# A change to a kernel

A Trainium2 kernel in raw Bass. Each change is traced through the code before it is run; then its result is given, and at the end why.

## The inputs

From the reference program:

~~~python
kernel_name = 'mk_seq_postln_d1_jaxref_r8_26aad3'
_drawn_inputs = setup_inputs
def setup_inputs(seed: int=0):
    np.random.seed(seed)
    _w = jnp.asarray
    def _L0_attn_setup():
        import jax, jax.numpy as jnp
        import numpy as np
        import math
        NUM_HEADS = 8
        D_HEAD = 128
        DEPTH = 1
        LAMBDA_INIT = 0.8 - 0.6 * math.exp(-0.3 * DEPTH)
        EPS = 1e-05
        key = jax.random.key(seed)
        ks = jax.random.split(key, 10)
        B, N, D = (2, 256, 128)
        s = 0.02
        return {'X': jax.random.normal(ks[0], (B, N, D), jnp.float32), 'Wq': jax.random.normal(ks[1], (2 * D_HEAD * NUM_HEADS, D), jnp.float32) * s, 'Wk': jax.random.normal(ks[2], (2 * D_HEAD * NUM_HEADS, D), jnp.float32) * s, 'Wv': jax.random.normal(ks[3], (2 * D_HEAD * NUM_HEADS, D), jnp.float32) * s, 'Wo': jax.random.normal(ks[4], (D, 2 * D_HEAD * NUM_HEADS), jnp.float32) * s, 'lambda_q1': jax.random.normal(ks[5], (NUM_HEADS, D_HEAD), jnp.float32) * 0.1, 'lambda_k1': jax.random.normal(ks[6], (NUM_HEADS, D_HEAD), jnp.float32) * 0.1, 'lambda_q2': jax.random.normal(ks[7], (NUM_HEADS, D_HEAD), jnp.float32) * 0.1, 'lambda_k2': jax.random.normal(ks[8], (NUM_HEADS, D_HEAD), jnp.float32) * 0.1, 'rms_scale': jnp.ones((2 * D_HEAD,), jnp.float32)}
    _L0_attn_in = _L0_attn_setup()
    def _L0_ffn_setup():
        import jax, jax.numpy as jnp
        import numpy as np
        NUM_EXPERTS = 8
        EXPERT_CAPACITY = 2.0
        key = jax.random.key(seed)
        k1, k2, k3, k4 = jax.random.split(key, 4)
        B, T, C, H, E = (4, 512, 128, 512, NUM_EXPERTS)
        x = jax.random.normal(k1, (B, T, C), jnp.float32)
        gate_w = jax.random.normal(k2, (C, E), jnp.float32) * 0.02
        w1 = jax.random.normal(k3, (E, C, H), jnp.float32) * 0.02
        w2 = jax.random.normal(k4, (E, H, C), jnp.float32) * 0.02
        return {'x': x, 'gate_w': gate_w, 'w1': w1, 'w2': w2}
    _L0_ffn_in = _L0_ffn_setup()
    _d = {'L0_attn_X': _L0_attn_in['X'], 'L0_attn_Wq': _L0_attn_in['Wq'], 'L0_attn_Wk': _L0_attn_in['Wk'], 'L0_attn_Wv': _L0_attn_in['Wv'], 'L0_attn_Wo': _L0_attn_in['Wo'], 'L0_attn_lambda_q1': _L0_attn_in['lambda_q1'], 'L0_attn_lambda_k1': _L0_attn_in['lambda_k1'], 'L0_attn_lambda_q2': _L0_attn_in['lambda_q2'], 'L0_attn_lambda_k2': _L0_attn_in['lambda_k2'], 'L0_attn_rms_scale': _L0_attn_in['rms_scale'], 'L0_ffn_gate_w': _L0_ffn_in['gate_w'], 'L0_ffn_w1': _L0_ffn_in['w1'], 'L0_ffn_w2': _L0_ffn_in['w2']}
    _x0 = _d['L0_attn_X']
    _d['L0_attn_X'] = jax.random.normal(jax.random.fold_in(jax.random.key(seed), 1), (2, 1024, 128), dtype=_x0.dtype)
    del _x0
    return _d
def setup_inputs(seed=0):
    import zlib
    import numpy as np
    out = dict(_drawn_inputs(seed))
    spreads = {'L0_attn_rms_scale': (1.0, 0.2)}
    factors = {'L0_attn_lambda_k2': 3.025, 'L0_ffn_gate_w': 5.373, 'L0_ffn_w1': 4.805, 'L0_ffn_w2': 4.739}
    for name, (base, spread) in spreads.items():
        noise = np.random.default_rng([zlib.crc32(name.encode()), seed]).standard_normal(out[name].shape)
        drawn = base * np.exp(spread * noise) if base else spread * noise
        out[name] = jnp.asarray(drawn.astype(out[name].dtype))
    for name, factor in factors.items():
        out[name] = (out[name] * factor).astype(out[name].dtype)
    return out
~~~

## The kernel

This version passes the check below. Parts that the changes do not touch are left out, as marked.

~~~python
import concourse.bass as bass
from concourse import mybir
from contextlib import ExitStack
import math
F32 = mybir.dt.float32
F32R = mybir.dt.float32r
I32 = mybir.dt.int32
ALU = mybir.AluOpType
ACT = mybir.ActivationFunctionType
AX = mybir.AxisListType
def need(eng, sem, value):
    if isinstance(value, int) and value <= 0:
        return
    eng.wait_ge(sem, value)
def build(nc, X, Wq, Wk, Wv, Wo, lq1, lk1, lq2, lk2, rms_scale, gate_w, w1, w2, out):
    B, N, D = X.shape
    H, DH = lq1.shape
    DV = 2 * DH
    E = gate_w.shape[1]
    F = w1.shape[2]
    P = 128
    QT = N // P
    KT = N // P
    TPH = B * QT
    GT = 4
    GPH = TPH // GT
    NC = 512
    NCH = N // NC
    CAP = int(2.0 * N / E)
    LAMBDA_INIT = 0.8 - 0.6 * math.exp(-0.3)
    SCALE = 1.0 / math.sqrt(DH)
# ... lines 32 to 37 stand in the diff
    LEVELS = 30 // LB
    LAG_T = 1
    LAG_U = 6
    LAG_O = 10
    LAG_Y = 11
# ... lines 43 to 45 left out
    with ctx:
        def sb(name, shape, dt=F32):
            return ctx.enter_context(nc.sbuf_tensor(name, shape, dt))
        def ps(name, shape, dt=F32):
            return ctx.enter_context(nc.psum_tensor(name, shape, dt))
        def sem(name):
            return ctx.enter_context(nc.semaphore(name))
        xres = sb("xres", [P, TPH, D])
        xk_hi = sb("xk_hi", [P, TPH, D], F32R)
        xk_lo = sb("xk_lo", [P, TPH, D], F32R)
        xt_hi = sb("xt_hi", [P, B * N], F32R)
        xt_lo = sb("xt_lo", [P, B * N], F32R)
        q_hi = sb("q_hi", [P, B, 2, N], F32R)
        q_lo = sb("q_lo", [P, B, 2, N], F32R)
        prob = sb("prob", [P, 2, 2, N])
        attn = sb("attn", [P, 2, N])
        at32 = sb("at32", [P, 2, N])
        at_hi = sb("at_hi", [P, 2, KT, NC], F32R)
        at_lo = sb("at_lo", [P, 2, KT, NC], F32R)
        u_hi = sb("u_hi", [P, NC], F32R)
        u_lo = sb("u_lo", [P, NC], F32R)
# ... lines 67 to 75 left out
        ww_hi = sb("ww_hi", [P, WWN], F32R)
        ww_lo = sb("ww_lo", [P, WWN], F32R)
        rms_c = sb("rms_c", [P, 2])
        rms_raw = sb("rms_raw", [P, 2])
        ident = sb("ident", [P, P])
# ... lines 81 to 89 left out
        psum1 = sb("psum1", [P, TPH])
# ... lines 91 to 93 left out
        osq = sb("osq", [P, 2, DV])
        ssq = sb("ssq", [P, 2])
        es1 = sb("es1", [P, 2])
        s1sq = sb("s1sq", [P, TPH])
        eps_c = sb("eps_c", [P, 1])
# ... lines 99 to 119 stand in the diff
        pr = sb("pr", [P, QT, R])
        pst = sb("pst", [P, 3, TPH])
        p_rows = weights[0:R, 0:N]
        rows = weights[:, N:2 * N]
        tie, cum = prob[:, 1, 0, :], prob[:, 1, 1, :]
        sel = sb("sel", [R, P])
        grp = sb("grp", [P, P])
        base = sb("base", [P, 1], I32)
        cand = sb("cand", [P, 1], I32)
        jcur = sb("jcur", [P, 1], I32)
        step = sb("step", [P, 1], I32)
        pw = sb("pw", [P, 1])
        cnt = sb("cnt", [P, 1])
        hit = sb("hit", [P, 1])
# ... lines 134 to 139 stand in the diff
        o_ps = ps("o_ps", [P, NC])
        x_in = [sem(f"x_in{b}") for b in range(B)]
        qk_in, vo_in, lam_in_s, rms_in = sem("qk_in"), sem("vo_in"), sem("lam_in_s"), sem("rms_in")
        const_ready = sem("const_ready")
        xt_ready, xt_hi_done, xt_split = sem("xt_ready"), sem("xt_hi_done"), sem("xt_split")
        xk_hi_done, xk_split = sem("xk_hi_done"), sem("xk_split")
        lam_prod, lam_sum, lam_exp, lam_diag, lam_ps = (
            sem("lam_prod"), sem("lam_sum"), sem("lam_exp"), sem("lam_diag"), sem("lam_ps"))
        lam_ready, lam_head, rms_ready = sem("lam_ready"), sem("lam_head"), sem("rms_ready")
        m_ready, m_hi_done, m_split = sem("m_ready"), sem("m_hi_done"), sem("m_split")
        q_ready, q_hi_done, q_split = sem("q_ready"), sem("q_hi_done"), sem("q_split")
        wt_ready, wt_hi_done, wt_split = sem("wt_ready"), sem("wt_hi_done"), sem("wt_split")
        wp_ready, wp_hi_done, wp_split, ww_installed = (
            sem("wp_ready"), sem("wp_hi_done"), sem("wp_split"), sem("ww_installed"))
        scores_ready, negmax_ready, prob_ready = sem("scores_ready"), sem("negmax_ready"), sem("prob_ready")
        rs2_ready, coef_ready, attn_ready = sem("rs2_ready"), sem("coef_ready"), sem("attn_ready")
        t_ready, t_copied, at_hi_done, at_split = sem("t_ready"), sem("t_copied"), sem("at_hi_done"), sem("at_split")
        u_ready, u_hi_done, u_split = sem("u_ready"), sem("u_hi_done"), sem("u_split")
        s1sq_ready = sem("s1sq_ready")
        o_ready, ssq_ready, es1_ready, var_ready, fac_ready, y_added = (
            sem("o_ready"), sem("ssq_ready"), sem("es1_ready"), sem("var_ready"), sem("fac_ready"), sem("y_added"))
        out_done = sem("out_done")
# ... lines 162 to 183 stand in the diff
        def exists(h, r, first):
            return not (first and r < 0)
        block = ctx.enter_context(nc.Block())
        def heads(eng, slot):
            for i in range(TPH):
                slot(0, i, True, False, False)
            with eng.Fori(1, H - 1) as h:
                for i in range(TPH):
                    slot(h, i, False, False, False)
            for i in range(TPH):
                slot(H - 1, i, False, True, False)
            for i in range(TPH, TPH + LAG_Y):
# ... lines 196 to 205 stand in the diff
                sp.dma_start(xres[:, b * QT:(b + 1) * QT, :],
                             X[b].rearrange("(t p) d -> p t d", p=P)).then_inc(x_in[b], 16)
            wq_v = Wq.rearrange("(h m e) d -> h e m d", m=2, e=P)
# ... lines 209 to 211 left out
            def load_qk(h):
                sp.dma_start(wq_s[:, :, :], wq_v[bass.ds(h, 1)].rearrange("a e m d -> (a e) m d")).then_inc(qk_in, 16)
                sp.dma_start(wk_s[:, :, :], wk_v[bass.ds(h, 1)].rearrange("a e m d -> (a e) m d")).then_inc(qk_in, 16)
# ... lines 215 to 221 left out
            with nc.allow_non_contiguous_dma(reason="256 numbers, once"):
                sp.dma_start(rms_raw[:, :], rms_scale.rearrange("(m e) -> e m", e=P)).then_inc(rms_in, 16)
            with sp.Fori(1, H) as h:
                sp.wait_ge(m_ready, h)
                load_qk(h)
                sp.wait_ge(wp_ready, h)
                load_vo(h)
            sp.dma_start(gate_s[:, :], gate_w).then_inc(gate_in, 16)
            w2_v = w2.rearrange("e (f p) c -> e p f c", p=P)
            def load_w1(e):
                sp.dma_start(w1_raw, w1[bass.ds(e, 1)].rearrange("a c f -> (a c) f")).then_inc(w1_in, 16)
# ... lines 233 to 258 stand in the diff
                             x1[:, b * QT:(b + 1) * QT, :]).then_inc(out_done, 16)
            sp.wait_ge(out_done, 16 * B)
        @block.gpsimd
        def _(pool):
            pool.memset(ident[:, :], 0.0).then_inc(const_ready, 1)
            pool.memset(ones[:, :], 1.0).then_inc(const_ready, 1)
            pool.memset(neg_half[:, :], -0.5).then_inc(const_ready, 1)
            pool.memset(eps_c[:, :], EPS * DV).then_inc(const_ready, 1)
            pool.wait_ge(const_ready, 4)
            pool.affine_select(out=ident[:, :], in_=ident[:, :], compare_op=ALU.not_equal, fill=1.0, base=0,
                               pattern=[[-1, P]], channel_multiplier=1).then_inc(const_ready, 1)
# ... lines 270 to 274 left out
            def slot(h, i, first, last, tail):
                t = TPH * h + i
                r = i - LAG_O
                if exists(h, r, first) and r < TPH:
                    tt, par = t - LAG_O, r % 2
# ... lines 280 to 292 left out
                if exists(h, r, first) and r < TPH:
                    tt, par, g = t - LAG_T, r % 2, (r // GT) % 2
# ... lines 295 to 301 left out
                    src = at32[:, par, :].rearrange("p (k q) -> p k q", q=P)
# ... lines 303 to 316 left out
            pool.memset(grp[:, :], 1.0).then_inc(sel_ready, 1)
            pool.memset(base[:, :], 0).then_inc(sel_ready, 1)
            pool.memset(pw[:, :], float(2 ** (LB * (LEVELS - 1)))).then_inc(sel_ready, 1)
            pool.iota(jcur[:, :], pattern=[[0, 1]], base=0, channel_multiplier=1).then_inc(sel_ready, 1)
            for n, (buf, pat, mult) in enumerate((
                    (sel[:, :], [[1, P]], -REP),
                    (grp[:, :].rearrange("p (g j) -> p g j", j=REP), [[-REP, R], [0, REP]], 1))):
                pool.wait_ge(sel_ready, 5 + 2 * n)
                pool.affine_select(out=buf, in_=buf, compare_op=ALU.is_ge, fill=0.0, base=0, pattern=pat,
                                   channel_multiplier=mult).then_inc(sel_ready, 1)
# ... lines 327 to 348 stand in the diff
        @block.scalar
        def _(act):
            for b in range(B):
                act.wait_ge(xt_ready, b + 1)
                act.activation(xt_hi[:, b * N:(b + 1) * N], ring[b][:, :], ACT.Copy).then_inc(xt_hi_done, 1)
            def q_round(h, which, maps=(0, 1)):
                for m in maps:
                    b = 1 if which == "b" else 0
                    for c in range(NCH):
                        cols = slice(c * NC, (c + 1) * NC)
# ... lines 359 to 363 left out
            def slot(h, i, first, last, tail):
# ... lines 365 to 388 left out
                if exists(h, r, first) and r < TPH:
                    tt = t - LAG_T
# ... lines 391 to 395 left out
                if exists(h, r, first) and r < TPH:
                    tt, par = t - LAG_O, r % 2
                    act.wait_ge(o_ready, tt + 1)
                    need(act, var_ready, tt - 1)
                    need(act, ssq_ready, tt - 1)
                    act.activation(osq[:, par, :], o_ps[:, 0:DV], ACT.Square,
                                   accum_out=ssq[:, par:par + 1]).then_inc(ssq_ready, 1)
            heads(act, slot)
            def ln_squares(n):
                b = n % B
                act.wait_ge(ln_cent, n + 1)
                act.activation(sq[:, b * QT:(b + 1) * QT, :], x1[:, b * QT:(b + 1) * QT, :],
                               ACT.Square).then_inc(ln_sq, 1)
# ... lines 409 to 432 stand in the diff
                act.activation(x1[:, b * QT:(b + 1) * QT, :], ring[b][:, :].rearrange("p (t d) -> p t d", d=D),
                               ACT.Copy).then_inc(back_copied, 1)
            for n in range(B, 2 * B):
                ln_squares(n)
        @block.vector
        def _(dve):
            for b in range(B):
                dve.wait_ge(x_in[b], 16)
                s = slice(b * QT, (b + 1) * QT)
                dve.tensor_copy(xk_hi[:, s, :], xres[:, s, :]).then_inc(xk_hi_done, 1)
# ... lines 443 to 447 left out
            def m_parts(h):
                dve.wait_ge(m_ready, h + 1)
                src = ring[0][:, 0:2 * D].rearrange("p (m d) -> p m d", m=2)
# ... lines 451 to 454 left out
            def q_parts(h, which, maps=(0, 1)):
                for m in maps:
                    b = 1 if which == "b" else 0
                    for c in range(NCH):
                        cols = slice(c * NC, (c + 1) * NC)
# ... lines 460 to 571 left out
            def layer_norm_end(n):
                s = slice((n % B) * QT, (n % B + 1) * QT)
                dve.wait_ge(ln_fac, n + 1)
                dve.scalar_tensor_tensor(out=x1[:, s, :], in0=x1[:, s, :], scalar=math.sqrt(D),
                                         in1=stat[:, 2, s].unsqueeze(2).broadcast_to([P, QT, D]),
                                         op0=ALU.mult, op1=ALU.mult).then_inc(ln_done, 1)
            def norms(n0):
# ... lines 579 to 582 left out
                for n in range(n0, n0 + B):
                    layer_norm_sums(n)
                for n in range(n0, n0 + B):
# ... lines 586 to 603 stand in the diff
                return a.unsqueeze(2).broadcast_to([P, TPH, E])
            dve.wait_ge(gate_ready, 1)
            dve.tensor_reduce(pst[:, 0, :], lg, axis=AX.X, op=ALU.max).then_inc(gate_step, 1)
            dve.wait_ge(gate_step, 1)
            dve.tensor_tensor(pv, lg, over_e(pst[:, 0, :]), ALU.subtract).then_inc(gate_step, 1)
# ... lines 609 to 612 left out
            dve.wait_ge(gate_step, 4)
            dve.tensor_tensor(pv, pv, over_e(pst[:, 2, :]), ALU.mult).then_inc(gate_step, 1)
            dve.wait_ge(prows_ready, 1)
# ... lines 616 to 622 stand in the diff
            with dve.Fori(0, LEVELS) as lv:
                dve.wait_ge(next_ready, 1 + 3 * lv)
                dve.tensor_tensor(cand[:, :], base[:, :], jcur[:, :], ALU.bitwise_or).then_inc(cand_ready, 1)
                dve.wait_ge(cand_ready, lv + 1)
                dve.tensor_scalar(tie, rows, cand[:, :].bitcast(F32), None, ALU.is_ge, ALU.add,
                                  accum_out=cnt[:, :]).then_inc(cnt_ready, 1)
                dve.tensor_scalar(jcur[:, :], jcur[:, :], LB, None,
                                  ALU.logical_shift_right).then_inc(next_ready, 1)
# ... lines 631 to 638 left out
            dve.wait_ge(next_ready, 1 + 3 * LEVELS)
            thr = base[:, :].bitcast(F32)
            dve.tensor_scalar(tie, rows, thr, None, ALU.is_gt, ALU.add, accum_out=cnt_gt[:, :]).then_inc(tie_step, 1)
            dve.wait_ge(tie_step, 1)
            dve.tensor_scalar(free_n[:, :], cnt_gt[:, :], -1.0, float(CAP), ALU.mult, ALU.add).then_inc(tie_step, 1)
            dve.tensor_scalar(tie, rows, thr, None, ALU.is_equal).then_inc(tie_step, 1)
            dve.wait_ge(tie_step, 3)
            dve.tensor_tensor_scan(cum, tie, tie, 0.0, ALU.add, ALU.max).then_inc(tie_step, 1)
            dve.wait_ge(tie_step, 4)
# ... lines 648 to 687 stand in the diff
        def _(pe):
            pe.wait_ge(const_ready, 5)
            for b in range(B):
                pe.wait_ge(x_in[b], 16)
                for j in range(QT):
                    last_t = pe.transpose(ring[b][:, j * P:(j + 1) * P], xres[:, b * QT + j, :], ident[:, :])
                last_t.then_inc(xt_ready, 1)
            def three(dst, a_hi, a_lo, b_hi, b_lo, start=True, stop=True):
                pe.matmul(dst, a_hi, b_hi, start=start, stop=False)
                pe.matmul(dst, a_hi, b_lo, start=False, stop=False)
                return pe.matmul(dst, a_lo, b_hi, start=False, stop=stop)
# ... lines 699 to 704 left out
            def q_product(h, which, maps=(0, 1)):
                b = 1 if which == "b" else 0
                for m in maps:
                    for c in range(NCH):
                        cols = slice(b * N + c * NC, b * N + (c + 1) * NC)
# ... lines 710 to 720 left out
            def slot(h, i, first, last, tail):
                t = TPH * h + i
                if not tail:
                    b, qt = i // QT, i % QT
                    q = slice(qt * P, (qt + 1) * P)
                    for m in range(2):
# ... lines 727 to 737 left out
                        for c in range(NCH):
# ... lines 739 to 742 left out
                            cols = slice(b * N + c * NC, b * N + (c + 1) * NC)
# ... lines 744 to 747 left out
                if exists(h, r, first) and r < TPH:
                    tt = t - LAG_T
                    pe.wait_ge(attn_ready, tt + 1)
                    need(pe, t_copied, tt)
                    for k in range(KT):
                        last_t = pe.transpose(t_ps[:, k * P:(k + 1) * P], attn[:, r % 2, k * P:(k + 1) * P],
# ... lines 754 to 777 left out
                if put_in[2]:
                    for m in range(2):
                        last_w = pe.matmul(ring[0][:, 0:D], wv_s[:, m, :], wot_s[:, m, :],
                                           start=(m == 0), stop=(m == 1))
# ... lines 782 to 787 stand in the diff
                if put_in[0]:
                    q_product(h, "b", (1,))
                if put_in[1]:
                    q_product(h + 1, "a", (1,))
                if put_in[2]:
                    pe.wait_ge(vo_in, 32 * (h + 1))
                    for m in range(2):
                        pe.transpose(ring[1][:, m * P:(m + 1) * P], wv_s[:, m, :], ident[:, :])
                    for m in range(2):
# ... lines 797 to 813 stand in the diff
                for j in range(QT):
                    last_t = pe.transpose(ring[b][:, j * P:(j + 1) * P], x1[:, b * QT + j, :], ident[:, :])
                last_t.then_inc(x1t_ready, 1)
            pe.wait_ge(gate_in, 16)
            pe.wait_ge(x1t_copied, B)
# ... lines 819 to 825 stand in the diff
            for j in range(QT):
                last_p = pe.transpose(t_ps[0:R, j * P:(j + 1) * P], pr[:, j, :], ident[:, :])
            last_p.then_inc(prows_ready, 1)
            pe.wait_ge(prows_copied, 1)
            pe.wait_ge(sel_ready, 9)
            for c in range(NCH):
                last_r = pe.matmul(t_ps[:, c * NC:(c + 1) * NC], sel[:, :], p_rows[:, c * NC:(c + 1) * NC],
                                   start=True, stop=True)
            last_r.then_inc(rows_ready, 1)
# ... lines 835 to 873 stand in the diff
                last_t.then_inc(back_ready, 1)
_INS = ["L0_attn_X", "L0_attn_Wq", "L0_attn_Wk", "L0_attn_Wv", "L0_attn_Wo", "L0_attn_lambda_q1",
# ... lines 876 to 892 left out
~~~

## The check

Each version is built for the chip and then run in the instruction-level simulator with its race detector on. The run must end, and the outputs must be finite and agree with the reference within bounds. A version can fail by a data race, a semaphore race, a deadlock, NaN or inf, wrong values, a read of memory that it has not written, or a refusal by the build. The simulator fills memory that was never written with NaN and refuses most reads of bytes that still belong to an earlier tile.

## Change 1, to the kernel above

~~~diff
--- before.py
+++ after.py
@@ -32,6 +32,9 @@
     EPS = 1e-5
     WWN = DV + D
     FT = F // P
+    CT = CAP // P
+    SL = B * CAP
+    assert CAP % P == 0 and SL == NC
     R = B * E
     REP = P // R
     LB = REP.bit_length() - 1
@@ -99,21 +102,32 @@
         var_o = sb("var_o", [P, 2])
         fac = sb("fac", [P, 2])
         x1 = xres
-        x1t = prob[:, 0].rearrange("p m n -> p (m n)")
-        acc_t = prob[:, 1].rearrange("p m n -> p (m n)")
+        acc_t = prob[:, 0].rearrange("p m n -> p (m n)")
         sq = attn[:, :, :].rearrange("p a n -> p (a n)").rearrange("p (t d) -> p t d", d=D)
-        gelu = attn
+        x1_hi, x1_lo = xk_hi, xk_lo
         w1_raw = at32[:, 0, 0:F]
         w2_raw = at32[:, 0, F:2 * F]
-        prod = at32[:, 1, :]
-        w1_hi = xk_hi[:, 0:FT, :]
-        w1_lo = xk_lo[:, 0:FT, :]
-        w2_hi = xk_hi[:, FT:2 * FT, :]
-        w2_lo = xk_lo[:, FT:2 * FT, :]
-        g_hi = at_hi[:, :, :, :].rearrange("p b (f c) n -> p b f c n", c=NCH)
-        g_lo = at_lo[:, :, :, :].rearrange("p b (f c) n -> p b f c n", c=NCH)
+        w1_hi, w2_hi = (xt_hi[:, n * F:(n + 1) * F].rearrange("p (f c) -> p f c", c=P) for n in range(2))
+        w1_lo, w2_lo = (xt_lo[:, n * F:(n + 1) * F].rearrange("p (f c) -> p f c", c=P) for n in range(2))
+        gat = at_hi[:, 0].rearrange("p k n -> p (k n)").rearrange("p (b t s) -> p b t s", b=B, s=CAP)
+        sca = at_lo[:, 0].rearrange("p k n -> p (k n)").rearrange("p (b s t) -> p b s t", b=B, t=N)
+        xs_hi, xs_lo = u_hi, u_lo
+        gelu = attn[:, :, :].rearrange("p a (c n) -> p (a c) n", n=SL)
+        g_hi = q_hi[:, 0].rearrange("p m (c n) -> p (m c) n", n=SL)
+        g_lo = q_lo[:, 0].rearrange("p m (c n) -> p (m c) n", n=SL)
+        yt = osq[:, :, :].rearrange("p a n -> p (a n)")
+        y_hi = q_hi[:, 1, 0, 0:SL].rearrange("p (s d) -> p s d", d=D)
+        y_lo = q_lo[:, 1, 0, 0:SL].rearrange("p (s d) -> p s d", d=D)
+        prod = at32[:, 1, :].rearrange("p (a n) -> p a n", n=NC)
         weights = sb("weights", [P, B * N])
-        tick = sb("tick", [P, B, FT])
+        slot_of = prob[:, 1].rearrange("p m n -> p (m n)")
+        slot_row = sb("slot_row", [P, CAP])
+        slot_col = sb("slot_col", [P, CT])
+        slot_row_i = sb("slot_row_i", [P, CAP], I32)
+        slot_col_i = sb("slot_col_i", [P, CT], I32)
+        slot_tok = sb("slot_tok", [P, QT, R])
+        slot_e = sb("slot_e", [P, QT, B])
+        tick = sb("tick", [P, B])
         gate_s = sb("gate_s", [D, E])
         stat = sb("stat", [P, 4, TPH])
         ln_eps = sb("ln_eps", [P, TPH])
@@ -134,6 +148,7 @@
         cnt_gt = sb("cnt_gt", [P, 1])
         free_n = sb("free_n", [P, 1])
         w_dram = nc.dram_tensor("w_dram", (R, N), F32).ap()
+        slot_dram = nc.dram_tensor("slot_dram", (R, N), F32).ap()
         ring = [ps("ring_a", [P, N]), ps("ring_b", [P, N])]
         t_ps = ps("t_ps", [P, N])
         u_ps = ps("u_ps", [P, NC])
@@ -162,22 +177,28 @@
         eps_ready, ln_sum, ln_mean, ln_cent, ln_sq, ln_ssq, ln_var, ln_fac, ln_done = (
             sem("eps_ready"), sem("ln_sum"), sem("ln_mean"), sem("ln_cent"), sem("ln_sq"), sem("ln_ssq"),
             sem("ln_var"), sem("ln_fac"), sem("ln_done"))
-        gate_in, x1t_ready, x1t_copied, x1t_hi_done, x1t_split, acc_ready = (
-            sem("gate_in"), sem("x1t_ready"), sem("x1t_copied"), sem("x1t_hi_done"), sem("x1t_split"),
-            sem("acc_ready"))
+        gate_in, x1t_ready, x1t_copied, x1_hi_done, x1_split = (
+            sem("gate_in"), sem("x1t_ready"), sem("x1t_copied"), sem("x1_hi_done"), sem("x1_split"))
         gate_ready, gate_step, gate_exp, prows_ready, prows_copied, rows_ready, rows_copied = (
             sem("gate_ready"), sem("gate_step"), sem("gate_exp"), sem("prows_ready"), sem("prows_copied"),
             sem("rows_ready"), sem("rows_copied"))
         sel_ready, base_ready, cand_ready, cnt_ready, hit_ready, votes_ready, step_ready = (
             sem("sel_ready"), sem("base_ready"), sem("cand_ready"), sem("cnt_ready"), sem("hit_ready"),
             sem("votes_ready"), sem("step_ready"))
-        next_ready, tie_step, w_stored, w_in = (
-            sem("next_ready"), sem("tie_step"), sem("w_stored"), [sem("w_in0"), sem("w_in1")])
+        next_ready, tie_step, w_stored, slots_stored = (
+            sem("next_ready"), sem("tie_step"), sem("w_stored"), sem("slots_stored"))
+        w_in, slots_in = [sem(f"w_in{b}") for b in range(B)], [sem(f"slots_in{b}") for b in range(B)]
+        slot_tok_ready, slot_tok_copied, slot_e_ready, gat_ready, sca_ready = (
+            sem("slot_tok_ready"), sem("slot_tok_copied"), sem("slot_e_ready"), sem("gat_ready"),
+            sem("sca_ready"))
         w1_in, w2_in, w1_hi_done, w1_split, w2_hi_done, w2_split = (
             sem("w1_in"), sem("w2_in"), sem("w1_hi_done"), sem("w1_split"), sem("w2_hi_done"), sem("w2_split"))
-        up_ready, gelu_ready, g_hi_done, g_split, down_ready, prod_ready, acc_added = (
-            sem("up_ready"), sem("gelu_ready"), sem("g_hi_done"), sem("g_split"), sem("down_ready"),
-            sem("prod_ready"), sem("acc_added"))
+        xs_ready, xs_hi_done, xs_lo_done, up_ready, gelu_ready, g_hi_done, g_split = (
+            sem("xs_ready"), sem("xs_hi_done"), sem("xs_lo_done"), sem("up_ready"), sem("gelu_ready"),
+            sem("g_hi_done"), sem("g_split"))
+        down_ready, yt_copied, y_ready, y_hi_done, y_split, out_ready, prod_ready, acc_added = (
+            sem("down_ready"), sem("yt_copied"), sem("y_ready"), sem("y_hi_done"), sem("y_split"),
+            sem("out_ready"), sem("prod_ready"), sem("acc_added"))
         back_ready, back_copied, ticked = sem("back_ready"), sem("back_copied"), sem("ticked")
         def q_index(h, which, m):
             return 4 * h + (2 if which == "b" else 0) + m
@@ -196,10 +217,13 @@
                 slot(H - 1, i, False, True, True)
         def experts(eng, step_of):
             step_of(0, True, False)
-            with eng.Fori(1, E - 1) as e:
+            step_of(1, False, False)
+            with eng.Fori(2, E - 1) as e:
                 step_of(e, False, False)
             step_of(E - 1, False, False)
             step_of(E, False, True)
+        def is_at(e, n):
+            return isinstance(e, int) and e == n
         @block.sync
         def _(sp):
             for b in range(B):
@@ -233,26 +257,50 @@
             def load_w2(e):
                 sp.dma_start(w2_raw.rearrange("p (f c) -> p f c", f=FT),
                              w2_v[bass.ds(e, 1)].rearrange("a p f c -> (a p) f c")).then_inc(w2_in, 16)
-            def load_weights(e, b):
-                src = w_dram.rearrange("(b e) n -> b e n", b=B)[b][bass.ds(e, 1), :]
-                sp.dma_start(weights[:, b * N:(b + 1) * N],
-                             src.rearrange("a n -> (a n)").partition_broadcast(P)).then_inc(w_in[b], 16)
+            def load_row(dst, rows_d, e, b, came):
+                src = rows_d.rearrange("(b e) n -> b e n", b=B)[b][bass.ds(e, 1), :]
+                sp.dma_start(dst[:, b * N:(b + 1) * N],
+                             src.rearrange("a n -> (a n)").partition_broadcast(P)).then_inc(came[b], 16)
             sp.wait_ge(at_split, H * TPH)
             load_w1(0)
             load_w2(0)
-            sp.wait_ge(tie_step, 7)
+            sp.wait_ge(rows_copied, 1)
             sp.dma_start(w_dram, rows[0:P:REP, :]).then_inc(w_stored, 16)
+            sp.wait_ge(tie_step, 8)
+            sp.dma_start(slot_dram, cum[0:P:REP, :]).then_inc(slots_stored, 16)
+            sp.wait_ge(slots_stored, 16)
+            sp.wait_ge(slot_tok_ready, 1)
+            for b in range(B):
+                load_row(slot_of, slot_dram, 0, b, slots_in)
             sp.wait_ge(w_stored, 16)
             for b in range(B):
-                load_weights(0, b)
-            with sp.Fori(0, E - 1) as e:
-                sp.wait_ge(w1_split, e + 1)
-                load_w1(e + 1)
-                sp.wait_ge(w2_split, e + 1)
-                load_w2(e + 1)
+                load_row(weights, w_dram, 0, b, w_in)
+            def next_w1(e):
+                sp.wait_ge(w1_split, e)
+                load_w1(e)
+            def next_w2(e):
+                sp.wait_ge(w2_split, e)
+                load_w2(e)
+            def next_slots(e):
                 for b in range(B):
-                    sp.wait_ge(prod_ready, 2 * e + b + 1)
-                    load_weights(e + 1, b)
+                    sp.wait_ge(sca_ready, 2 * (e - 1) + b + 1)
+                    load_row(slot_of, slot_dram, e, b, slots_in)
+            def next_weights(e):
+                for b in range(B):
+                    sp.wait_ge(prod_ready, NCH * (B * (e - 1) + b + 1))
+                    load_row(weights, w_dram, e, b, w_in)
+            for e in (1, 2):
+                next_w1(e)
+                next_w2(e)
+            next_slots(1)
+            with sp.Fori(1, E - 2) as e:
+                next_w1(e + 2)
+                next_weights(e)
+                next_w2(e + 2)
+                next_slots(e + 1)
+            next_weights(E - 2)
+            next_slots(E - 1)
+            next_weights(E - 1)
             for b in range(B):
                 sp.wait_ge(ln_done, B + b + 1)
                 sp.dma_start(out[b].rearrange("(t p) d -> p t d", p=P),
@@ -327,22 +375,37 @@
                 pool.wait_ge(sel_ready, 6 + 2 * n)
                 pool.affine_select(out=buf, in_=buf, compare_op=ALU.is_ge, fill=0.0, base=REP - 1,
                                    pattern=[[-a, c] for a, c in pat], channel_multiplier=-mult).then_inc(sel_ready, 1)
+            pool.iota(slot_row_i[:, :], pattern=[[1, CAP]], base=1, channel_multiplier=0).then_inc(sel_ready, 1)
+            pool.iota(slot_col_i[:, :], pattern=[[P, CT]], base=1, channel_multiplier=1).then_inc(sel_ready, 1)
             for n in range(B):
                 ln_factors(n)
-            def g_round(e, b):
-                for f in range(FT):
-                    n = 2 * FT * e + FT * b + f
-                    pool.wait_ge(gelu_ready, n + 1)
-                    if f == 0:
-                        need(pool, down_ready, 2 * (e - 1) + b + 1)
-                    pool.tensor_tensor(tick[:, b, f:f + 1], eps_c[:, 0:1], eps_c[:, 0:1],
-                                       ALU.mult).then_inc(ticked, 1)
-                    pool.tensor_scalar(g_hi[:, b, f, :, :], gelu[:, f % 2, :].rearrange("p (c n) -> p c n", c=NCH),
-                                       1.0, 0.0, ALU.mult, ALU.add).then_inc(g_hi_done, 1)
+            for b in range(B):
+                s = slice(b * QT, (b + 1) * QT)
+                pool.wait_ge(x1_hi_done, b + 1)
+                pool.tensor_tensor(x1_lo[:, s, :], x1[:, s, :], x1_hi[:, s, :].bitcast(F32),
+                                   ALU.subtract).then_inc(x1_split, 1)
+            def add_out(e):
+                for k in range(B * NCH):
+                    n = B * NCH * e + k
+                    pool.wait_ge(prod_ready, n + 1)
+                    c = slice(k * NC, (k + 1) * NC)
+                    pool.tensor_tensor(acc_t[:, c], acc_t[:, c], prod[:, k % 2, :], ALU.add).then_inc(acc_added, 1)
+            def scatter_ones(e):
+                for b in range(B):
+                    pool.wait_ge(slots_in[b], 16 * (e + 1))
+                    need(pool, out_ready, B * NCH * (e - 1) + NCH * (b + 1))
+                    pool.tensor_tensor(tick[:, b:b + 1], eps_c[:, 0:1], eps_c[:, 0:1], ALU.mult).then_inc(ticked, 1)
+                    for j in range(CT):
+                        last_c = pool.tensor_scalar(sca[:, b, j, :], slot_of[:, b * N:(b + 1) * N],
+                                                    slot_col[:, j:j + 1], None, ALU.is_equal)
+                    last_c.then_inc(sca_ready, 1)
             def ffn(e, first, tail):
+                if not first:
+                    add_out(e - 1)
+                else:
+                    pool.wait_ge(slot_tok_copied, 3)
                 if not tail:
-                    for b in range(B):
-                        g_round(e, b)
+                    scatter_ones(e)
             experts(pool, ffn)
             for n in range(B, 2 * B):
                 ln_factors(n)
@@ -409,24 +472,50 @@
             for n in range(B):
                 ln_squares(n)
             for b in range(B):
-                c = slice(b * N, (b + 1) * N)
                 act.wait_ge(x1t_ready, b + 1)
-                act.activation(x1t[:, c], ring[b][:, :], ACT.Copy).then_inc(x1t_copied, 1)
-                act.activation(xt_hi[:, c], ring[b][:, :], ACT.Copy).then_inc(x1t_hi_done, 1)
+                act.activation(acc_t[:, b * N:(b + 1) * N], ring[b][:, :], ACT.Copy).then_inc(x1t_copied, 1)
+            for b in range(B):
+                s = slice(b * QT, (b + 1) * QT)
+                act.activation(x1_hi[:, s, :], x1[:, s, :], ACT.Copy).then_inc(x1_hi_done, 1)
             act.wait_ge(gate_step, 2)
             act.activation(pr[:, :, :], pr[:, :, :], ACT.Exp).then_inc(gate_exp, 1)
-            act.wait_ge(x1t_copied, B)
-            act.wait_ge(tie_step, 7)
-            act.activation(acc_t, x1t, ACT.Copy).then_inc(acc_ready, 1)
+            def w_round(raw, hi, came, used, hi_done, e):
+                act.wait_ge(came, 16 * (e + 1))
+                if not is_at(e, 0):
+                    act.wait_ge(*used)
+                act.activation(hi, raw.rearrange("p (f c) -> p f c", c=P), ACT.Copy).then_inc(hi_done, 1)
+            def xs_round(e):
+                act.wait_ge(xs_ready, 2 * (e + 1) - 1)
+                if not is_at(e, 0):
+                    act.wait_ge(up_ready, FT * e)
+                act.activation(xs_hi[:, :], u_ps[:, :], ACT.Copy).then_inc(xs_hi_done, 1)
+            w_round(w1_raw, w1_hi, w1_in, None, w1_hi_done, 0)
+            w_round(w2_raw, w2_hi, w2_in, None, w2_hi_done, 0)
+            xs_round(0)
             def ffn(e, first, tail):
                 if tail:
                     return
-                for b in range(B):
-                    for f in range(FT):
-                        n = 2 * FT * e + FT * b + f
-                        act.wait_ge(up_ready, n + 1)
-                        need(act, g_split, n - 1)
-                        act.activation(gelu[:, f % 2, :], ring[f % 2][:, :], ACT.Gelu).then_inc(gelu_ready, 1)
+                for f in range(FT):
+                    n = FT * e + f
+                    act.wait_ge(up_ready, n + 1)
+                    need(act, g_split, n - FT + 1)
+                    act.activation(gelu[:, f, :], ring[0][:, (f % 2) * SL:(f % 2 + 1) * SL],
+                                   ACT.Gelu).then_inc(gelu_ready, 1)
+                    act.wait_ge(gelu_ready, n + 1)
+                    need(act, down_ready, e)
+                    act.activation(g_hi[:, f, :], gelu[:, f, :], ACT.Copy).then_inc(g_hi_done, 1)
+                if not is_at(e, E - 1):
+                    w_round(w1_raw, w1_hi, w1_in, (up_ready, FT * (e + 1)), w1_hi_done, e + 1)
+                    xs_round(e + 1)
+                act.wait_ge(down_ready, e + 1)
+                need(act, y_ready, e)
+                act.activation(yt, t_ps[:, 0:SL], ACT.Copy).then_inc(yt_copied, 1)
+                if not is_at(e, E - 1):
+                    w_round(w2_raw, w2_hi, w2_in, (down_ready, e + 1), w2_hi_done, e + 1)
+                act.wait_ge(y_ready, e + 1)
+                need(act, out_ready, B * NCH * e)
+                act.activation(y_hi, t_ps[:, NC:NC + SL].rearrange("p (s d) -> p s d", d=D),
+                               ACT.Copy).then_inc(y_hi_done, 1)
             experts(act, ffn)
             for b in range(B):
                 act.wait_ge(back_ready, b + 1)
@@ -586,18 +675,10 @@
                     layer_norm_end(n)
             dve.wait_ge(y_added, H * TPH)
             norms(0)
-            def w_parts(raw, hi, lo, came, hi_done, split, e):
-                v = raw.rearrange("p (f c) -> p f c", c=P)
-                dve.wait_ge(came, 16 * (e + 1))
-                dve.tensor_copy(hi, v).then_inc(hi_done, 1)
+            def w_lower(raw, hi, lo, hi_done, split, e):
                 dve.wait_ge(hi_done, e + 1)
-                dve.tensor_tensor(lo, v, hi.bitcast(F32), ALU.subtract).then_inc(split, 1)
-            w_parts(w1_raw, w1_hi, w1_lo, w1_in, w1_hi_done, w1_split, 0)
-            for b in range(B):
-                c = slice(b * N, (b + 1) * N)
-                dve.wait_ge(x1t_hi_done, b + 1)
-                dve.tensor_tensor(xt_lo[:, c], ring[b][:, :], xt_hi[:, c].bitcast(F32),
-                                  ALU.subtract).then_inc(x1t_split, 1)
+                dve.tensor_tensor(lo, raw.rearrange("p (f c) -> p f c", c=P), hi.bitcast(F32),
+                                  ALU.subtract).then_inc(split, 1)
             lg = o_ps[:, 0:QT * R].rearrange("p (t b e) -> p (t b) e", b=B, e=E)
             pv = pr[:, :, :].rearrange("p t (b e) -> p (t b) e", e=E)
             def over_e(a):
@@ -616,7 +697,9 @@
             dve.tensor_copy(p_rows, t_ps[0:R, :]).then_inc(prows_copied, 1)
             dve.wait_ge(rows_ready, 1)
             dve.tensor_copy(rows, t_ps[:, :]).then_inc(rows_copied, 1)
-            dve.wait_ge(sel_ready, 9)
+            dve.wait_ge(sel_ready, 11)
+            dve.tensor_copy(slot_row[:, :], slot_row_i[:, :]).then_inc(slot_tok_copied, 1)
+            dve.tensor_copy(slot_col[:, :], slot_col_i[:, :]).then_inc(slot_tok_copied, 1)
             dve.tensor_scalar(jcur[:, :], jcur[:, :], REP - 1, LB * (LEVELS - 1), ALU.bitwise_and,
                               ALU.logical_shift_left).then_inc(next_ready, 1)
             dve.wait_ge(rows_copied, 1)
@@ -648,40 +731,67 @@
             dve.scalar_tensor_tensor(out=tie, in0=cum, scalar=free_n[:, :], in1=tie, op0=ALU.is_gt,
                                      op1=ALU.mult).then_inc(tie_step, 1)
             dve.wait_ge(tie_step, 5)
-            dve.scalar_tensor_tensor(out=cum, in0=rows, scalar=thr, in1=tie, op0=ALU.is_ge,
+            dve.scalar_tensor_tensor(out=tie, in0=rows, scalar=thr, in1=tie, op0=ALU.is_ge,
                                      op1=ALU.subtract).then_inc(tie_step, 1)
             dve.wait_ge(tie_step, 6)
-            dve.tensor_tensor(rows, rows, cum, ALU.mult).then_inc(tie_step, 1)
-            def g_rest(e, b):
-                for f in range(FT):
-                    n = 2 * FT * e + FT * b + f
-                    dve.wait_ge(g_hi_done, n + 1)
-                    dve.tensor_tensor(g_lo[:, b, f, :, :], gelu[:, f % 2, :].rearrange("p (c n) -> p c n", c=NCH),
-                                      g_hi[:, b, f, :, :].bitcast(F32), ALU.subtract).then_inc(g_split, 1)
-            def add_unit(e, b):
-                u = 2 * e + b
-                c = slice(b * N, (b + 1) * N)
-                dve.wait_ge(w_in[b], 16 * (e + 1))
-                dve.wait_ge(down_ready, u + 1)
-                need(dve, acc_added, u)
-                dve.tensor_tensor(prod, t_ps[:, :], weights[:, c], ALU.mult).then_inc(prod_ready, 1)
-                dve.wait_ge(prod_ready, u + 1)
-                if b == 0 and isinstance(e, int) and e == 0:
-                    dve.wait_ge(acc_ready, 1)
-                dve.tensor_tensor(acc_t[:, c], acc_t[:, c], prod, ALU.add).then_inc(acc_added, 1)
+            dve.tensor_tensor_scan(cum, tie, tie, 0.0, ALU.add, ALU.max).then_inc(tie_step, 1)
+            dve.wait_ge(tie_step, 7)
+            dve.tensor_tensor(cum, cum, tie, ALU.mult).then_inc(tie_step, 1)
+            def gather_ones(e):
+                if not is_at(e, 0):
+                    dve.wait_ge(xs_ready, 2 * e)
+                need(dve, gat_ready, 2 * e)
+                dve.tensor_copy(slot_e[:, :, :].rearrange("p t (b a) -> p t b a", a=1),
+                                slot_tok[:, :, :].rearrange("p t (b e) -> p t b e", e=E)[:, :, :, bass.ds(e, 1)]
+                                ).then_inc(slot_e_ready, 1)
+                dve.wait_ge(slot_e_ready, e + 1)
+                for b in range(B):
+                    for j in range(QT):
+                        last_c = dve.tensor_scalar(gat[:, b, j, :], slot_row[:, :], slot_e[:, j, b:b + 1], None,
+                                                   ALU.is_equal)
+                    last_c.then_inc(gat_ready, 1)
+            def xs_lower(e):
+                dve.wait_ge(xs_ready, 2 * (e + 1))
+                if not is_at(e, 0):
+                    dve.wait_ge(up_ready, FT * e)
+                dve.tensor_copy(xs_lo[:, :], o_ps[:, :]).then_inc(xs_lo_done, 1)
+            def weighted(e):
+                for k in range(B * NCH):
+                    n, b = B * NCH * e + k, k // NCH
+                    if k % NCH == 0:
+                        dve.wait_ge(w_in[b], 16 * (e + 1))
+                    dve.wait_ge(out_ready, n + 1)
+                    need(dve, acc_added, n - 1)
+                    dve.tensor_tensor(prod[:, k % 2, :], ring[1][:, (k % 2) * NC:(k % 2 + 1) * NC],
+                                      weights[:, k * NC:(k + 1) * NC], ALU.mult).then_inc(prod_ready, 1)
+            dve.wait_ge(slot_tok_ready, 1)
+            dve.tensor_copy(slot_tok[:, :, :], t_ps[:, :].rearrange("p (t r j) -> p t r j", r=R, j=REP)[:, :, :, 0]
+                            ).then_inc(slot_tok_copied, 1)
+            dve.wait_ge(slot_tok_copied, 3)
+            gather_ones(0)
+            w_lower(w1_raw, w1_hi, w1_lo, w1_hi_done, w1_split, 0)
+            w_lower(w2_raw, w2_hi, w2_lo, w2_hi_done, w2_split, 0)
+            xs_lower(0)
             def ffn(e, first, tail):
                 if not tail:
-                    g_rest(e, 0)
+                    if not is_at(e, E - 1):
+                        gather_ones(e + 1)
+                    for f in range(FT):
+                        n = FT * e + f
+                        dve.wait_ge(g_hi_done, n + 1)
+                        dve.tensor_tensor(g_lo[:, f, :], gelu[:, f, :], g_hi[:, f, :].bitcast(F32),
+                                          ALU.subtract).then_inc(g_split, 1)
+                    if not is_at(e, E - 1):
+                        w_lower(w1_raw, w1_hi, w1_lo, w1_hi_done, w1_split, e + 1)
+                        xs_lower(e + 1)
                 if not first:
-                    add_unit(e - 1, 1)
-                if tail:
-                    return
-                w_parts(w2_raw, w2_hi, w2_lo, w2_in, w2_hi_done, w2_split, e)
-                g_rest(e, 1)
-                if not (isinstance(e, int) and e == E - 1):
-                    dve.wait_ge(up_ready, 2 * FT * (e + 1))
-                    w_parts(w1_raw, w1_hi, w1_lo, w1_in, w1_hi_done, w1_split, e + 1)
-                add_unit(e, 0)
+                    weighted(e - 1)
+                if not tail:
+                    if not is_at(e, E - 1):
+                        w_lower(w2_raw, w2_hi, w2_lo, w2_hi_done, w2_split, e + 1)
+                    dve.wait_ge(y_hi_done, e + 1)
+                    dve.tensor_tensor(y_lo, t_ps[:, NC:NC + SL].rearrange("p (s d) -> p s d", d=D),
+                                      y_hi.bitcast(F32), ALU.subtract).then_inc(y_split, 1)
             experts(dve, ffn)
             norms(B)
         @block.tensor
@@ -782,6 +892,17 @@
                     last_w.then_inc(wp_ready, 1)
                 if put_in[3]:
                     m_product(h + 1)
+                r = i - LAG_O
+                if exists(h, r, first) and r < TPH:
+                    tt, j = t - LAG_O, r % GT
+                    g = GPH * h + r // GT
+                    if j == 0:
+                        pe.wait_ge(u_split, g + 1)
+                    if r == 0:
+                        pe.wait_ge(ww_installed, 2 * (h + 1))
+                    need(pe, y_added, tt)
+                    q = slice(j * P, (j + 1) * P)
+                    three(o_ps[:, 0:WWN], u_hi[:, q], u_lo[:, q], ww_hi[:, :], ww_lo[:, :]).then_inc(o_ready, 1)
                 put_in = [i == AT_QB[1] and not tail, i == AT_QA[1] and not last, i == AT_WT and not tail]
                 if any(put_in):
                     pe.wait_ge(prob_ready, 2 * t + 2)
@@ -797,17 +918,6 @@
                         last_w = pe.transpose(ring[1][:, NC + m * P:NC + (m + 1) * P], wo_s[:, m * P:(m + 1) * P],
                                               ident[:, :])
                     last_w.then_inc(wt_ready, 1)
-                r = i - LAG_O
-                if exists(h, r, first) and r < TPH:
-                    tt, j = t - LAG_O, r % GT
-                    g = GPH * h + r // GT
-                    if j == 0:
-                        pe.wait_ge(u_split, g + 1)
-                    if r == 0:
-                        pe.wait_ge(ww_installed, 2 * (h + 1))
-                    need(pe, y_added, tt)
-                    q = slice(j * P, (j + 1) * P)
-                    three(o_ps[:, 0:WWN], u_hi[:, q], u_lo[:, q], ww_hi[:, :], ww_lo[:, :]).then_inc(o_ready, 1)
             heads(pe, slot)
             for b in range(B):
                 pe.wait_ge(ln_done, b + 1)
@@ -819,7 +929,7 @@
             for b in range(B):
                 for j in range(QT):
                     last_g = pe.matmul(o_ps[:, j * R + b * E:j * R + (b + 1) * E],
-                                       x1t[:, b * N + j * P:b * N + (j + 1) * P], gate_s[:, :],
+                                       acc_t[:, b * N + j * P:b * N + (j + 1) * P], gate_s[:, :],
                                        start=True, stop=True)
             last_g.then_inc(gate_ready, 1)
             pe.wait_ge(gate_step, 5)
@@ -835,39 +945,72 @@
             with pe.Fori(0, LEVELS) as lv:
                 pe.wait_ge(hit_ready, lv + 1)
                 pe.matmul(u_ps[:, 0:1], grp[:, :], hit[:, :], start=True, stop=True).then_inc(votes_ready, 1)
-            pe.wait_ge(x1t_split, B)
-            def up(e, b):
+            pe.wait_ge(tie_step, 8)
+            for j in range(QT):
+                last_t = pe.transpose(t_ps[:, j * P:(j + 1) * P], cum[:, j * P:(j + 1) * P], ident[:, :])
+            last_t.then_inc(slot_tok_ready, 1)
+            def gather(e):
+                for part, (dst, src) in enumerate(((u_ps, x1_hi), (o_ps, x1_lo))):
+                    for b in range(B):
+                        if part == 0:
+                            pe.wait_ge(gat_ready, 2 * e + b + 1)
+                        if b == 0 and not is_at(e, 0):
+                            pe.wait_ge((xs_hi_done, xs_lo_done)[part], e)
+                        for j in range(QT):
+                            last_x = pe.matmul(dst[:, b * CAP:(b + 1) * CAP], src[:, b * QT + j, :],
+                                               gat[:, b, j, :], start=(j == 0), stop=(j == QT - 1))
+                    last_x.then_inc(xs_ready, 1)
+            def up(e):
+                pe.wait_ge(w1_split, e + 1)
+                pe.wait_ge(xs_hi_done, e + 1)
+                pe.wait_ge(xs_lo_done, e + 1)
                 for f in range(FT):
-                    n = 2 * FT * e + FT * b + f
-                    if b == 0 and f == 0:
-                        pe.wait_ge(w1_split, e + 1)
-                    need(pe, gelu_ready, n - 1)
-                    for c in range(NCH):
-                        cols = slice(b * N + c * NC, b * N + (c + 1) * NC)
-                        last_h = three(ring[f % 2][:, c * NC:(c + 1) * NC], w1_hi[:, f, :], w1_lo[:, f, :],
-                                       xt_hi[:, cols], xt_lo[:, cols])
-                    last_h.then_inc(up_ready, 1)
-            def down(e, b):
+                    need(pe, gelu_ready, FT * e + f - 1)
+                    three(ring[0][:, (f % 2) * SL:(f % 2 + 1) * SL], w1_hi[:, f, :], w1_lo[:, f, :],
+                          xs_hi[:, :], xs_lo[:, :]).then_inc(up_ready, 1)
+            def down(e):
                 pe.wait_ge(w2_split, e + 1)
-                need(pe, prod_ready, 2 * e + b)
+                need(pe, yt_copied, e)
                 for f in range(FT):
-                    pe.wait_ge(g_split, 2 * FT * e + FT * b + f + 1)
-                    for c in range(NCH):
-                        last_d = three(t_ps[:, c * NC:(c + 1) * NC], w2_hi[:, f, :], w2_lo[:, f, :],
-                                       g_hi[:, b, f, c, :], g_lo[:, b, f, c, :],
-                                       start=(f == 0), stop=(f == FT - 1))
+                    pe.wait_ge(g_split, FT * e + f + 1)
+                    last_d = three(t_ps[:, 0:SL], w2_hi[:, f, :], w2_lo[:, f, :], g_hi[:, f, :], g_lo[:, f, :],
+                                   start=(f == 0), stop=(f == FT - 1))
                 last_d.then_inc(down_ready, 1)
+            def y_slots(e):
+                pe.wait_ge(yt_copied, e + 1)
+                need(pe, y_split, e)
+                for j in range(B * CT):
+                    last_t = pe.transpose(t_ps[:, NC + j * P:NC + (j + 1) * P], yt[:, j * P:(j + 1) * P],
+                                          ident[:, :])
+                last_t.then_inc(y_ready, 1)
+            def scatter(e):
+                pe.wait_ge(y_split, e + 1)
+                for k in range(B * NCH):
+                    n, b, c = B * NCH * e + k, k // NCH, k % NCH
+                    if c == 0:
+                        pe.wait_ge(sca_ready, 2 * e + b + 1)
+                    need(pe, prod_ready, n - 1)
+                    for j in range(CT):
+                        for part, y_part in enumerate((y_hi, y_lo)):
+                            last_o = pe.matmul(ring[1][:, (k % 2) * NC:(k % 2 + 1) * NC], y_part[:, b * CT + j, :],
+                                               sca[:, b, j, c * NC:(c + 1) * NC],
+                                               start=(j == 0 and part == 0), stop=(j == CT - 1 and part == 1))
+                    last_o.then_inc(out_ready, 1)
+            pe.wait_ge(x1_split, B)
+            gather(0)
             def ffn(e, first, tail):
                 if not tail:
-                    up(e, 0)
+                    up(e)
+                    if not is_at(e, E - 1):
+                        gather(e + 1)
+                    down(e)
                 if not first:
-                    down(e - 1, 1)
+                    scatter(e - 1)
                 if not tail:
-                    up(e, 1)
-                    down(e, 0)
+                    y_slots(e)
             experts(pe, ffn)
             for b in range(B):
-                pe.wait_ge(acc_added, 2 * E - 1 + b)
+                pe.wait_ge(acc_added, B * NCH * (E - 1) + NCH * (b + 1))
                 for j in range(QT):
                     last_t = pe.transpose(ring[b][:, j * P:(j + 1) * P],
                                           acc_t[:, b * N + j * P:b * N + (j + 1) * P], ident[:, :])
~~~

### Trace

1. Hunks in order.
- Constants: CT=2, SL=512, CAP=256, FT=4, R=16, REP=8, TPH=16.
- Aliases: acc_t=prob[:,0], slot_of=prob[:,1], x1_hi/lo=xk_*, w1/w2 parts in xt_*, gat in at_hi[:,0], sca in at_lo[:,0], xs in u_*, g and y parts in q_*, yt=osq, prod in two halves; small new tensors; slot_dram.
- Semaphores renamed and added; `experts` peels expert 1.
- sp: new stores and row loads.
- pool: two iotas, x1_lo, add_out, scatter_ones.
- act: w_round, xs_round, new ffn.
- dve: w_lower, slot numbering, gather_ones, xs_lower, weighted.
- pe: o-product block moved up in slot; gate reads acc_t; gather, up, down, y_slots, scatter.

2. Values. tie becomes the 0/1 mask, the scan gives a running count, `cum*tie` gives slots 1..256; tie_step ends at 8. Row p of rows is r=p//8, so `(t r j)[...,0]` yields slot_tok[token,t,r], r=b*E+e. gat compares with slot_row=1..256, sca with slot_col=1+p+128j, matching y index b*CT+j. Unchosen tokens have a zero sca column, so unmasked weights are harmless. Shapes: gat 2·8·256=4096=KT·NC, sca 2·2·1024=4096.

3. sp before the loop. Does the slot load overwrite cum or tie early? It follows `slots_stored 16` and `slot_tok_ready 1`, and the pe transposes behind the latter wait on tie_step 8. The weights load follows `w_stored 16`; the last dve reads of rows precede tie_step 6, and sp waited on 8. p_rows was consumed before rows_ready. slots_in[b] and w_in[b] have one DMA in flight each, gated by sca_ready and prod_ready. Closed.

4. Deadlock in sp order? next_w1(1) needs w1_split 1, given in the dve prologue. next_w1(2) needs w1_split 2, from dve ffn(0), after act ffn(0) with w1_in 32: available. next_w2(2) needs w2_split 2, also ffn(0). next_slots(1) needs sca_ready 1,2: pool ffn(0). Loop e=1: next_w1(3) needs dve ffn(1) before weighted(0). next_weights(1) needs prod_ready 2,4 from weighted(0) in dve ffn(1), needing w_in 16 and scatter(0). next_w2(3) follows. next_slots(2) needs sca_ready 3,4, from scatter_ones(1) after add_out(0) and out_ready 2,4. weighted(1) sits in ffn(2) and needs weights(1), already loaded. e=5 loads w1(7), weights(5), w2(7), slots(6); then weights(6), slots(7), weights(7). weights(6) needs weighted(5) in ffn(6); slots(7) needs sca of expert 6, needing slots(6). No cycle.

5. scatter, weighted, add_out for n: scatter waits prod_ready n-1 (bank of n-2 read), weighted waits out_ready n+1 and acc_added n-1 (prod half of n-2 read), add_out waits prod_ready n+1. In pool ffn(e), add_out(e-1) precedes `out_ready 4(e-1)+2(b+1)`, which guards sca[b] against scatter(e-1). scatter(e-1) needs sca_ready 2(e-1)+b+1, raised in ffn(e-1). acc_t chunk k of expert e against e-1: prod_ready n+1 follows acc_added n-1 ≥ n-3. The final wait gives 30 and 32; ring[0] transposes at 30 follow y_split and all gelus; ring[1] at 32. Counts agree.

6. sca_ready with 2e+b+1 and gat_ready: single producers, in queue order. The last-of-group increments cover disjoint writes.

7. PSUM t_ps at start. rows were copied before the threshold loop, so the cum transposes are safe. dve reads t_ps for slot_tok (slot_tok_copied 3), then gather_ones(0). down(0) waits w2_split 1, raised after dve's own wait on slot_tok_copied 3. Closed. Bank 0 (down, yt) and bank 1 (y_slots, y_hi, y_lo): down waits yt_copied e; y_slots waits y_split e; the dve read waits y_hi_done, so act and dve do not meet on bank 1.

8. u_ps and o_ps. gather(0) writes u_ps after the votes were read inside the level loop, before tie_step. o_ps logits were read before gate_step 2. Two groups share a bank, b=0 finished before b=1 starts; the Trainium skill, "PSUM — Partial Sum Buffer", states the second first_mm clears bits only, so the data stays. xs_ready runs 2e+1, 2e+2; act reads u_ps, dve reads o_ps, different banks. gather(e+1) waits xs_hi_done/xs_lo_done e+1. xs_hi rewrite waits up_ready 4e.

9. gather_ones(e+1): gat rewrite waits xs_ready 2(e+1); pe ffn(e) runs up(e), gather(e+1), which waits gat_ready from the head of dve ffn(e). slot_e rewrite waits gat_ready 2(e+1). No cycle.

10. Weights. w1_hi rewrite waits up_ready 4(e+1); the previous w_lower read of hi is covered since up(e) waited w1_split e+1. w1_lo rewrite follows w1_hi_done. raw reload waits split. w2 likewise through down_ready e+1. Expert 0 writes xt_* after attention: act order puts it behind gate_step 2.

11. up and gelu. up waits gelu_ready 4e+f-1: f=2 needs 4e+1, bank 0 read. f=0 needs 4e-1, gelu index 4e-2, bank 0. Closed. gelu[f] rewrite waits g_split n-3; act's own g_hi read precedes that. g_hi rewrite waits down_ready e; g_lo follows g_hi_done. Expert 0 gelu overwrites sq in attn, finished at ln_done. `act.wait_ge(gelu_ready, n+1)` closes the same-engine read. yt rewrite waits y_ready e. y_hi rewrite waits out_ready 4e, scatter(e-1), issued before y_slots(e); y_lo follows it.

12. ring[0] and ring[1] first use: act copies to acc_t finished at `x1t_copied B`. acc_t gate reads precede everything in ffn. x1_hi copy on act: after x1t_ready b+1, which followed ln_done. x1 rewritten at back: after acc_added, later than x1_split on pool. prod in at32[:,1] is free after attention.

13. slot_tok_copied has three increments on dve; waits are for 3 only. The slot_row copies wait sel_ready 11: 4 visible plus one left-out increment make 5, four selects 9, iotas 11. pe's `sel_ready 9`: the iotas are issued directly after the last select with no wait. Can an iota supply the ninth increment? The Trainium skill, "GPSIMD Engine Reference", says completion needs all eight cores and the queue is in order per core, so the select completes no later. The wait for 9 is met by the select; a strict detector reading remains a possibility. Pool's own waits go to 8, before the iotas.

14. Legality. Matmul operands pair F32R with F32R; producers write F32R as before. Pool `is_equal` with a pointer scalar, F32R output: the Trainium skill does not say. dve `bass.ds(e,1)` with a register e on SBUF is a dynamic offset in a 4-D read; no rule forbids by the printed lines, and it stays a build risk. Scan after tie_step 6 overwrites cum read at step 5, ordered. scatter_ones writes at_lo, gat at_hi, after attention's end.

15. Moved o block: its waits travel with it (u_split, ww_installed, y_added). It now precedes `prob_ready 2t+2`. act's slot body and the y_added producers are largely left out; the old order had the wait before, and y_added tt depends on earlier tiles only. ww_installed at r==0 depends on wp of head h; the AT_ constants are left out.

16. Semaphore count rises by about 20, and SBUF by about 3 KiB; the total cannot be formed.

17. Weighing. No printed line gives a certain fault. Residual risks: build refusal (step 14), sel_ready 9 (step 13), the moved block. The riskiest new access is the slot load over cum, closed by `sp.wait_ge(slot_tok_ready, 1)` with `slots_stored 16`. The forecast is a pass.

Verdict before the run: it passes the check (chance of passing: 62 in 100).

### Result

The version passed the check.

## Why change 1 passed

A near version deadlocked:

~~~text
DeadlockException: Deadlock detected!
simulate(): machine quiescent with 26 timeline(s) still parked — deadlock:
  core 0 I-137: parked on SemWait { wait: SyncWait { sync_type: semaphore, id: 214, ant_name: Some("prod_ready"), wait_mode: sem_ge_reg, wait_value: None, wait_reg: Some("SP_tmp_134") }, receive_overhead_ns: 0 }
  core 0 I-2097: parked on SemWait { wait: SyncWait { sync_type: semaphore, id: 195, ant_name: Some("w1_in"), wait_mode: sem_ge_imm, wait_value: Some(48), wait_reg: None }, receive_overhead_ns: 4 }
[cut]
~~~

From that version to this one:

~~~diff
--- before.py
+++ after.py
@@ -276,15 +276,30 @@
             for b in range(B):
                 load_row(weights, w_dram, 0, b, w_in)
-            with sp.Fori(0, E - 1) as e:
-                sp.wait_ge(w1_split, e + 1)
-                load_w1(e + 1)
+            def next_w1(e):
+                sp.wait_ge(w1_split, e)
+                load_w1(e)
+            def next_w2(e):
+                sp.wait_ge(w2_split, e)
+                load_w2(e)
+            def next_slots(e):
                 for b in range(B):
-                    sp.wait_ge(sca_ready, 2 * e + b + 1)
-                    load_row(slot_of, slot_dram, e + 1, b, slots_in)
-                sp.wait_ge(w2_split, e + 1)
-                load_w2(e + 1)
+                    sp.wait_ge(sca_ready, 2 * (e - 1) + b + 1)
+                    load_row(slot_of, slot_dram, e, b, slots_in)
+            def next_weights(e):
                 for b in range(B):
-                    sp.wait_ge(prod_ready, 2 * NCH * e + NCH * (b + 1))
-                    load_row(weights, w_dram, e + 1, b, w_in)
+                    sp.wait_ge(prod_ready, NCH * (B * (e - 1) + b + 1))
+                    load_row(weights, w_dram, e, b, w_in)
+            for e in (1, 2):
+                next_w1(e)
+                next_w2(e)
+            next_slots(1)
+            with sp.Fori(1, E - 2) as e:
+                next_w1(e + 2)
+                next_weights(e)
+                next_w2(e + 2)
+                next_slots(e + 1)
+            next_weights(E - 2)
+            next_slots(E - 1)
+            next_weights(E - 1)
             for b in range(B):
                 sp.wait_ge(ln_done, B + b + 1)
~~~

The easiest place to break is the order of waits on sp, which runs them one after another. The rule comes from the code: `weighted(e - 1)` stands in dve's `ffn(e)` behind `w_lower(w1_raw, ..., e + 1)`, so w1 of expert e+1 must be issued before sp waits on `prod_ready` of expert e-1.

The near version broke this. Its first trip loads w1(1), then waits for `prod_ready` 2 and 4, and would load w1(2) only on the next trip. Those counts come from `weighted(0)` in dve's `ffn(1)`, behind `w1_hi_done` 3. That increment comes from act's `w_round` for expert 2, which waits for `w1_in` 16·3 = 48.

The message shows both ends. I-137 is parked on `prod_ready` through `SP_tmp_134`. I-2097 is parked on `w1_in` 48, and `w_round` holds the only printed wait on that semaphore. The dve link is traced from the code, since the message is cut.

This version issues `next_w1(1)` and `next_w1(2)` before its loop, and puts `next_w1(e + 2)` ahead of `next_weights(e)`. On trip 1, `w1_split` 3 needs w1(2) and earlier loads such as w2(1), all already issued, and dve raises it before `weighted(0)`. The single `w1_raw` buffer stays guarded by `sp.wait_ge(w1_split, e)`. The pass is a simulator result; a chip was not run.

The trace in hindsight. Step 4 decided it: it walked sp's waits against dve's `ffn` order, where the near version deadlocked. Step 17 ranked the slot load over `cum` as riskiest instead.

Step 16 is false in "Semaphore count rises by about 20": 18 are added and 3 removed, a net 15.

Step 13 inferred a fifth `sel_ready` increment from left-out lines. Step 8 (the votes read) and step 15 also rested on left-out lines. Step 14 left Pool `is_equal` and the `bass.ds(e, 1)` read open.

The result settles these for the build and the simulator: both operands build, `sel_ready` 9 raises no race, and the moved block does not hang. The chip was not run.

To carry over. When a consumer stage is lagged by one iteration behind a prefetch stage on the same engine, walk the DMA-issuing engine's waits in order. Check that every load needed by the prefetch that stands ahead of a lagged stage is issued before the wait on the count that this lagged stage raises.
